# A change to a kernel

A Trainium2 kernel in raw Bass. Each change is traced through the code before it is run; then its result is given, and at the end why.

## The inputs

From the reference program:

~~~python
kernel_name = 'mk_gnn_resnorm_d4_gnn_r16_01fff4'
~~~

The reference program's inputs, by name, type and shape:

~~~text
x: float32 [6250, 128]
src: int32 [100000]
dst: int32 [100000]
edge_attr_3: float32 [100000, 3]
edge_weight: float32 [100000]
L0_gnn_W_att_w: float32 [128, 128]
L0_gnn_W_att_b: float32 [128]
L0_gnn_W1_w: float32 [128, 128]
L0_gnn_W1_b: float32 [128]
L0_gnn_W2_w: float32 [128, 128]
L0_gnn_W2_b: float32 [128]
L0_gnn_a: float32 [256, 1]
L1_gnn_Wq: float32 [128, 128]
L1_gnn_Wk: float32 [128, 128]
L1_gnn_Wv: float32 [128, 128]
L1_gnn_We: float32 [3, 4]
L1_gnn_Wo: float32 [128, 128]
L1_gnn_bo: float32 [128]
L1_gnn_Wm: float32 [256, 128]
L1_gnn_bm: float32 [128]
L2_gnn_We1: float32 [256, 64]
L2_gnn_be1: float32 [64]
L2_gnn_We2: float32 [64, 64]
L2_gnn_be2: float32 [64]
L2_gnn_Wn1: float32 [192, 128]
L2_gnn_bn1: float32 [128]
L2_gnn_Wn2: float32 [128, 128]
L2_gnn_bn2: float32 [128]
L3_gnn_W1: float32 [128, 128]
L3_gnn_b1: float32 [128]
L3_gnn_W2: float32 [128, 128]
L3_gnn_b2: float32 [128]
~~~

## The kernel

This version passes the check below. Parts that the changes do not touch are left out, as marked.

~~~python
import concourse.bass as bass
from concourse import mybir
from contextlib import ExitStack
F32 = mybir.dt.float32
BF16 = mybir.dt.bfloat16
I32 = mybir.dt.int32
U32 = mybir.dt.uint32
ALU = mybir.AluOpType
ACT = mybir.ActivationFunctionType
AX = mybir.AxisListType
P = 128
D = 128
N, E = 6250, 100000
ET = -(-E // P)
BT = 4
NT = -(-N // (P * BT)) * BT
NB = NT // BT
NP = NT * P
G = 4
RING = 4
USED = -(-N // P)
STEPS = -(-(ET + USED - 1) // (G * RING)) * G * RING
GROUPS = STEPS // G
ITERS = GROUPS // RING
SB = -(-STEPS // P)
COLS = SB * P
CG = 8
CRING = 12
CSLOTS = CG * CRING
CSTEP_GROUPS = STEPS // CG
# ... lines 31 to 36 stand in the diff
PAD_DST = 1 << 20
SORT = 8 * P
SORT_TILES = SORT
KEY_TOP = 1 << 30
KEY_BITS = 13
KEY_PAD = 511.75
SCALE = float(HD) ** -0.5
# ... lines 44 to 46 left out
    def __init__(self, eng, sem, base=0):
        self.eng, self.sem, self.base, self.n = eng, sem, base, 0
# ... lines 49 to 51 left out
    def wait(self):
        self.eng.wait_ge(self.sem, self.base + self.n)
# ... lines 54 to 63 left out
def build(nc, x, edge_i, edge_f, W_att_w, W_att_b, W1_w, W1_b, W2_w, W2_b, a_vec,
# ... lines 65 to 67 left out
    with ctx:
# ... lines 69 to 71 left out
        def sem(name, early_only=True):
            if early_only and early_sems is not None:
                early_sems.append(early.enter_context(nc.semaphore(name)))
                return early_sems[-1]
            return ctx.enter_context(nc.semaphore(name))
        def dram(name, shape):
            return nc.dram_tensor(name, shape, F32, kind="Internal").ap()
        t0 = dram("table_attention", [NP, 2 * D])
        t1 = dram("table_key_value", [NP, 2 * D])
        t2 = dram("table_edge_mlp", [NP, EH])
        rel2_dram = nc.dram_tensor("rel2_dram", [COLS * P], BF16, kind="Internal").ap()
        t3 = dram("table_gcn1", [NP, D])
        t4 = dram("table_gcn2", [NP, D])
        sorted_dram = dram("sorted_dram", [SORT_TILES, P])
        step2_slot_dram = nc.dram_tensor("step2_slot_dram", [COLS], I32, kind="Internal").ap()
        step2_node_dram = nc.dram_tensor("step2_node_dram", [COLS], I32, kind="Internal").ap()
        step_need_dram = nc.dram_tensor("step_need_dram", [COLS], I32, kind="Internal").ap()
        step2_need_dram = nc.dram_tensor("step2_need_dram", [COLS], I32, kind="Internal").ap()
        rel1_dram = nc.dram_tensor("rel1_dram", [COLS * P], BF16, kind="Internal").ap()
        step_slot_dram = nc.dram_tensor("step_slot_dram", [COLS], I32, kind="Internal").ap()
        step_node_dram = nc.dram_tensor("step_node_dram", [COLS], I32, kind="Internal").ap()
        xs = sb("x_nodes", [P, NT, D])
        acc_all = sb("acc", [P, NT + CG - BT, AW])
        acc = acc_all[:, 0:NT, :]
        tab = sb("tab", [P, NT, AW])
        arena = sb("arena", [P, NT * 3 * D // 2 + RING * G * 2 * D])
# ... lines 98 to 104 stand in the diff
        rel_rows = arena[:, LOOK2 + CSLOTS * EH:LOOK2 + CSLOTS * EH + 2 * CG * P].bitcast(BF16).rearrange("p (k e) -> p k e", k=2)
        src_t = sb("src_t", [P, COLS], I32)
        dst_score = look[:, :, :].rearrange("p t c -> p (t c)")
        dis = sb("dis", [P, NT])
        neg_max = sb("neg_max", [P, NT + G - 1])
        src_i = sb("src_i", [P, COLS], I32)
        rel = sb("rel", [P, COLS])
        ew = sb("ew", [P, COLS])
        key = sb("key", [P, SORT])
        step_node = sb("step_node", [1, COLS], I32)
        idx_now = sb("idx_now", [P, CSLOTS], I32)
        rel_now = sb("rel_now", [P, CSLOTS])
        ew_now = sb("ew_now", [P, RING * CG])
        bias_now = sb("bias_now", [P, RING, G * H])
        hot = sb("hot", [P, RING, G, P], BF16)
# ... lines 120 to 123 left out
        small = sb("small", [P, RING, 8 * G])
        junk = sb("junk", [P, 2, G * D])
        put_i = sb("put_i", [P, RING, G], I32)
        iota_i = sb("iota_i", [P, P], I32)
# ... lines 128 to 182 left out
        tabf = tab[:, :, :].rearrange("p t c -> p (t c)")
# ... lines 184 to 196 left out
        at = [0]
        def tab_rows(words, rows=P):
            at[0] += words
            return tabf[0:rows, at[0] - words:at[0]]
# ... lines 201 to 203 left out
        step2_slot, step2_offset, step2_node = (tab_rows(STEPS, 1).bitcast(I32) for _ in range(3))
        step2_need = tab_rows(CSTEP_GROUPS, 1).bitcast(I32)
        keep = NT * 3 * EH // 2
        assert at[0] <= keep
        rel2 = tabf[:, keep:keep + COLS]
        dst2_t = tabf[:, keep + COLS:keep + 2 * COLS].bitcast(I32)
        pair = [ctx.enter_context(nc.psum_tensor(f"pair{n}", [P, 1024], F32)) for n in range(4)]
        bank = [pair[n // 2][:, (n % 2) * 512:(n % 2 + 1) * 512] for n in range(8)]
        tile_rows = ringf[:, 0:2 * COLS].bitcast(I32).rearrange("p (b e r) -> p b e r", b=SB, e=2)
        tile_rows_f = ringf[:, 2 * COLS:3 * COLS]
        pad_key = tile_rows_f.rearrange("p (b r) -> p b r", b=SB)
        sort_a = hot[:, :, :, :].rearrange("p a b c -> p (a b c)").bitcast(F32)
# ... lines 216 to 219 left out
        pre_now = hot[:, :, :, :].rearrange("p a b c -> p (a b c)").bitcast(F32).rearrange("p (k u f) -> p k u f", k=2, u=CG)
        hotT8 = hotT[:, :, :].rearrange("p a b -> p (a b)").rearrange("p (k e) -> p k e", k=2)
        s2 = wide[:, :, :, :].rearrange("p a b c -> p (a b c)")[:, P:P + 2 * CG * EH].rearrange("p (k e) -> p k e", k=2)
        zeros2 = wide[0:1, :, :, :].rearrange("p a b c -> p (a b c)")[:, P + 2 * CG * EH:2 * P + 3 * CG * EH].bitcast(BF16)[:, 0:512]
        hot8 = hotf[:, :, :, :].rearrange("p a b c -> p (a b c)").rearrange("p (k u e) -> p k u e", k=2, u=CG)
        step_slot = hot[:, :, :, :].rearrange("p a b c -> p (a b c)").bitcast(I32)[0:1, 0:STEPS]
# ... lines 226 to 231 stand in the diff
        gathered = [sem(f"gathered{g}", False) for g in range(RING)]
        conv_gathered = [sem(f"conv_gathered{g}", False) for g in range(CRING)]
        conv_count = [0] * CRING
        slots_out = sem("slots_out", False)
# ... lines 236 to 240 left out
        node_out, steps_got, keys_done, tiles_done = sem("node_out"), sem("steps_got"), sem("keys_done"), sem("tiles_done")
# ... lines 242 to 247 left out
        tiles_kept = sem("tiles_kept")
# ... lines 249 to 253 left out
        rel1_b = junk[:, 1, :].bitcast(BF16)[:, 0:COLS].rearrange("p (b e) -> p b e", b=SB)
        NW = [0]
        EARLY = 4
        with nc.Block() as block:
            @block.sync
            def _(sp):
                with nc.allow_non_contiguous_dma(reason="last dst of each tile, columns of biases"):
                    sp.dma_start(last_i[:, :], edge_i[:, 2 * P - 1:2 * P].rearrange("t one -> one t")).then_inc(loaded_dst, 16)
# ... lines 262 to 264 left out
                    def row(dst, vec):
# ... lines 266 to 269 left out
                    for b in range(SB):
                        n = min(P, ET - b * P)
                        sp.dma_start(tile_rows[0:n, b, :, :].rearrange("p e r -> p (e r)"), edge_i[b * P:b * P + n, :]).then_inc(loaded_tiles, 16)
# ... lines 273 to 305 left out
                    sp.dma_start(step_node[:, :], step_node_dram.rearrange("(one s) -> one s", one=1)).then_inc(node_in, 16)
                    sp.wait_ge(slots_done, 1)
                    sp.dma_start(step_slot_dram.rearrange("(b p) -> p b", p=P), slot_i[:, :]).then_inc(slots_out, 16)
                    sp.dma_start(step_need_dram.rearrange("(b p) -> p b", p=P), need_i[:, :]).then_inc(slots_out, 16)
# ... lines 310 to 324 left out
            def _(pool):
                q_.iota(iota_i[:, :], pattern=[[1, P]], base=0, channel_multiplier=0).then_inc(iota_made, 1)
                q_.iota(part_i[:, :], pattern=[[P, SB]], base=0, channel_multiplier=1).then_inc(iota_made, 1)
                q_.iota(src_i[0:1, 0:ET], pattern=[[1, ET]], base=0, channel_multiplier=0).then_inc(iota_made, 1)
# ... lines 329 to 338 left out
                pool.wait_ge(keys_done, 1)
                for b in range(SB):
                    at = bass.IndirectOffsetOnAxis(ap=put_i[:, :, :].rearrange("p a b -> p (a b)")[:, b:b + 1].bitcast(U32), axis=0)
                    q_.indirect_dma_start(got_i[:, b, :], None, edge_i, at).then_inc(steps_got, 16)
# ... lines 343 to 348 left out
            def _(dve):
# ... lines 350 to 360 left out
                ch(v.tensor_copy(kv_row[:, :], src_i[0:1, 0:ET]))
                dve.wait_ge(loaded_dst, 16)
                ch(v.tensor_scalar(out=last_i[:, :], in0=last_i[:, :], scalar1=7, scalar2=None, op0=ALU.logical_shift_right))
                ch.wait()
                ch(v.tensor_copy(junk[0:1, :, :].rearrange("p a b -> p (a b)")[:, 0:ET], last_i[:, :]))
                ch(v.tensor_copy(iota_b[:, :], iota[:, :]))
                ch.wait()
                v.tensor_add(kv_row[:, :], kv_row[:, :], junk[0:1, :, :].rearrange("p a b -> p (a b)")[:, 0:ET]).then_inc(tile_row_done, 1)
# ... lines 369 to 372 left out
                ch(v.tensor_copy(keys[:, 512:ET], bank[1][:, 0:ET - 512]))
                ch.wait()
                for b in range(SB):
                    ch(v.scalar_tensor_tensor(out=tabf[:, b * ET:(b + 1) * ET], in0=keys[:, :], scalar=part[:, b:b + 1],
                                              in1=one_row[:, :], op0=ALU.is_lt, op1=ALU.mult,
                                              accum_out=small[:, 0, b:b + 1]))
                ch.wait()
                ch(v.tensor_scalar(out=small[:, 1, 0:SB], in0=small[:, 0, 0:SB], scalar1=float(ET - 1), scalar2=None, op0=ALU.min))
                ch.wait()
# ... lines 382 to 396 stand in the diff
                ch(v.memset(b0[:, D + 2:AW], 0.0))
                ch(v.memset(w0[:, D:AW], 0.0))
                ch.wait()
                dve.wait_ge(w_T, 1)
                ch(v.tensor_copy(w0[:, 0:D], bank[4][:, 0:D]))
# ... lines 402 to 407 left out
                dve.sem_inc(w0_made, 1)
                dve.wait_ge(loaded_tiles, 16 * SB)
                v.tensor_copy(tile_rows_f.rearrange("p (b r) -> p b r", b=SB), tile_rows[:, :, 0, :]).then_inc(tiles_ready, 1)
                ch.wait()
                ch(v.tensor_scalar(out=small[:, 0, 0:SB], in0=small[:, 2, 0:SB], scalar1=float(NT - 1), scalar2=None, op0=ALU.min))
                ch.wait()
# ... lines 414 to 421 stand in the diff
                ch(v.tensor_scalar(out=pad_key, in0=tile_rows[:, :, 1, :], scalar1=float(1 << KEY_BITS), scalar2=KEY_PAD, op0=ALU.is_ge, op1=ALU.mult))
                ch(v.tensor_copy(sign_i[:, :], part[:, 0:1]))
                ch(v.memset(key[:, COLS:SORT], KEY_PAD))
                ch(v.tensor_scalar(out=part1[:, :], in0=part[:, :], scalar1=1.0, scalar2=None, op0=ALU.add))
                ch.wait()
# ... lines 427 to 429 left out
                ch(v.tensor_tensor(out=key[:, 0:COLS], in0=key[:, 0:COLS], in1=tile_rows_f, op=ALU.max))
# ... lines 431 to 434 left out
                ch(v.tensor_scalar(out=sign[:, 0:1], in0=sign[:, 1:2], scalar1=-2.0, scalar2=1.0, op0=ALU.mult, op1=ALU.add))
# ... lines 436 to 491 left out
            def _(pe):
                pe.wait_ge(tile_row_done, 1)
                t_.matmul(bank[0][:, 0:512], ones[0:1, :], kv_row[:, 0:512], start=True, stop=True)
                t_.matmul(bank[1][:, 0:ET - 512], ones[0:1, :], kv_row[:, 512:ET], start=True, stop=True).then_inc(keys_T, 1)
# ... lines 496 to 536 left out
                pe.wait_ge(tiles_kept, 1)
# ... lines 538 to 547 left out
            def _(act):
                def turned(b):
                    act.wait_ge(x_T, b + 1)
                    if b >= 2:
                        act.wait_ge(score_mm, b - 1)
                    s_.copy(rT[:, b % 2, :], bank[4][:, :]).then_inc(xT_kept, 1)
                turned(0)
                for b in range(NB):
                    if b + 1 < NB:
                        turned(b + 1)
                    act.wait_ge(score_mm, b + 1)
                    s_.activation(dst_score[:, b * BT * P:(b + 1) * BT * P], bank[7][:, :], ACT.Identity, bias=wad[:, 1:2]).then_inc(score_kept, 1)
# ... lines 560 to 565 left out
        def place(k, g, placed, *columns):
            for now, every in columns + ((idx_now, src_i),):
                last = s_.copy(now[:, g * G:(g + 1) * G], every[:, bass.ds(k * G, G)])
            last.then_inc(placed, 1)
        def gather(pool, i, g, past, table, width, placed):
            k = i * RING + g
            pool.wait_ge(placed, k + 1)
# ... lines 573 to 575 left out
            pool.sem_inc(rounds, 1)
            for u in range(G):
                slot = g * G + u
                q_.indirect_dma_start(ring[:, slot, 0:width], None, table, bass.IndirectOffsetOnAxis(
                    ap=idx_now[:, slot:slot + 1].bitcast(U32), axis=0)).then_inc(gathered[g], 16)
# ... lines 581 to 597 left out
        def norm_stats(ch, y, var):
            ch.eng.sem_inc(rounds, 1)
# ... lines 600 to 602 left out
            ch.eng.sem_inc(rounds, 1)
# ... lines 604 to 620 left out
        l0_placed, l0_logit, l0_wide, l0_sum, l0_v, l0_p = (
            sem(f"l0_{n}") for n in ("placed", "logit", "wide", "sum", "vector", "prob"))
# ... lines 623 to 636 left out
        with nc.Block() as block:
            @block.vector
            def _(dve):
                regs = node_regs(dve, "l0_node", RING)
                now_at = [0]
                def sorting():
# ... lines 643 to 662 left out
                    def turn():
                        ch.wait()
                        turned.append((now_at[0], now, then))
                        dve.sem_inc(sort_rows, 1)
# ... lines 667 to 744 left out
                    v.tensor_tensor(out=then.rearrange("q (b p) -> q b p", **by_block), in0=last_i.rearrange("q (b p) -> q b p", **by_block),
                                    in1=iota[:, 1:1 + SORT // P].unsqueeze(2).to_broadcast([P, SORT // P, P]), op=ALU.add).then_inc(sort_last, 1)
# ... lines 747 to 763 left out
                    v.tensor_copy(put_i[:, :, :].rearrange("p a b -> p (a b)")[:, 0:SB], e).then_inc(sort_steps, 1)
# ... lines 765 to 800 left out
                    dve.sem_inc(sort_rel, 1)
# ... lines 802 to 808 left out
                def step(i, g, past, left):
                    k = i * RING + g
                    ch = Chain(dve, l0_v, 2 * k)
                    add = back(*later(i, g, -3)) if past >= 3 else lambda u: None
# ... lines 813 to 832 left out
                def back(i, g):
                    k = i * RING + g
                    nodes = nodes_of(dve, regs, g)
                    def add(u):
# ... lines 837 to 852 left out
                dve.sem_inc(l0_acc[G - 1], 2)
                load_nodes(dve, regs, 0, 0)
                unrolled(step_and_load)
                for g in range(RING - 3, RING):
                    add = back(ITERS - 1, g)
# ... lines 858 to 861 left out
            def _(pool):
                pool.wait_ge(t0_out[0], 16 * ((NB + 1) // 2))
                pool.wait_ge(t0_out[1], 16 * (NB // 2))
                for g in range(RING):
                    gather(pool, 0, g, g, t0, D + 2, l0_placed)
                with pool.Fori(1, ITERS - 3) as i:
                    for g in range(RING):
                        gather(pool, i, g, RING, t0, D + 2, l0_placed)
                pool.wait_ge(sort_steps, 1)
                pool.wait_ge(sort_written, 16)
                for b in range(SB):
                    at = bass.IndirectOffsetOnAxis(ap=put_i[:, :, :].rearrange("p a b -> p (a b)")[:, b:b + 1].bitcast(U32), axis=0)
                    q_.indirect_dma_start(key[:, b * P:(b + 1) * P], None, sorted_dram, at).then_inc(sort_got, 16)
                for k in range(LOOKED_UP, GROUPS):
                    gather(pool, k // RING, k % RING, RING, t0, D + 2, l0_placed)
            @block.sync
            def _(sp):
                sp.wait_ge(sort_rows, len(turned))
                sp.dma_start(sorted_dram.rearrange("(p t) e -> p (t e)", p=P), turned[-1][1]).then_inc(sort_written, 16)
                with nc.allow_non_contiguous_dma(reason="step tables"):
                    sp.wait_ge(sort_nodes, 1)
                    sp.dma_start(step2_node_dram.rearrange("(b p) -> p b", p=P), part_i[:, :]).then_inc(sort_out, 16)
                    sp.wait_ge(sort_slots, 1)
                    sp.dma_start(step2_slot_dram.rearrange("(b p) -> p b", p=P), slot_i[:, :]).then_inc(sort_out, 16)
                    sp.dma_start(step2_need_dram.rearrange("(b p) -> p b", p=P), need_i[:, :]).then_inc(sort_out, 16)
                sp.wait_ge(sort_rows_out, 1)
                sp.dma_start(rel2_dram.rearrange("(b p e) -> p b e", p=P, b=SB), rel_out.rearrange("p (b e) -> p b e", b=SB)).then_inc(sort_out, 16)
                sp.wait_ge(sort_out, 64)
            @block.scalar
            def _(act):
# ... lines 892 to 896 left out
                def step(i, g, past, left):
                    k = i * RING + g
                    act.wait_ge(l0_logit, k + 1)
                    s_.activation(small[:, g, 0:G], lg[:, g, 1, 0:G], ACT.Exp).then_inc(l0_p, 1)
# ... lines 901 to 915 left out
            def _(pe):
# ... lines 917 to 929 left out
                def step(i, g, past, left):
# ... lines 931 to 966 left out
        with nc.Block() as block:
            @block.vector
            def _(dve):
                ch = Chain(dve, n1_v)
                def front(b):
# ... lines 972 to 980 left out
                    v.tensor_tensor(out=n1C[b % 3], in0=n1A[b % 2], in1=xs[:, four(b), :], op=ALU.add).then_inc(n1_c, 1)
# ... lines 982 to 999 left out
                def mixed(b):
# ... lines 1001 to 1003 left out
                    v.tensor_tensor(out=flat(n1Y), in0=bank[1 + 5 * (b % 2)][:, :], in1=flat(n1C[b % 3]), op=ALU.add).then_inc(n1_mixed, 1)
# ... lines 1005 to 1127 left out
            def _(pool):
                pool.wait_ge(n1_hn, NB)
                q_.memset(acc_all[:, :, :], 0.0)
            @block.sync
            def _(sp):
                for b in range(NB):
                    sp.wait_ge(n1_kv_kept, b + 1)
                    sp.dma_start(t1.rearrange("(t p) c -> p t c", p=P)[:, four(b), :],
                                 n1KV[b % 2].rearrange("p (t c) -> p t c", t=BT)).then_inc(t1_out[b % 2], 16)
                sp.wait_ge(t1_out[0], 16 * ((NB + 1) // 2))
                sp.wait_ge(t1_out[1], 16 * (NB // 2))
# ... lines 1139 to 1145 left out
        with nc.Block() as block:
            @block.gpsimd
            def _(pool):
                pool.wait_ge(t1_out[0], 16 * ((NB + 1) // 2))
                pool.wait_ge(t1_out[1], 16 * (NB // 2))
                edge_rounds(pool, lambda i, g, past, left: gather(pool, i, g, past, t1, 2 * D, l1_placed))
            @block.sync
            def _(sp):
                def rows(k, n):
                    sp.dma_start(rel1_rows[:, n, :], rel1_dram[bass.ds(k * G * P, 2 * G * P)].partition_broadcast(P)).then_inc(l1_rel_in[n], 16)
                for n in range(2):
                    rows(2 * n, n)
                with sp.Fori(1, ITERS) as i:
                    for n in range(2):
                        sp.wait_ge(l1_hotT, i * RING + 2 * n - 2)
                        rows(i * RING + 2 * n, n)
            @block.scalar
            def _(act):
# ... lines 1164 to 1183 left out
                def weights(i, g):
# ... lines 1185 to 1187 left out
                    s_.activation(small[:, g, 2:3], small[:, (g - 1) % RING, 1:2], ACT.Exp, scale=-1.0,
                                  bias=small[:, g, 1:2]).then_inc(l1_p, 1)
                def step(i, g, past, left):
# ... lines 1191 to 1208 left out
            def _(pe):
# ... lines 1210 to 1218 left out
                def summed(i, g):
# ... lines 1220 to 1226 left out
                def step(i, g, past, left):
# ... lines 1228 to 1233 left out
                    t_.matmul(MB[:, 0:P], small[:, g, 0:1].to_broadcast([P, P]), ident[:, :], start=True, stop=True).then_inc(l1_gmB, 1)
# ... lines 1235 to 1239 left out
            def _(dve):
                regs = node_regs(dve, "l1_node")
                L1 = 5
                def add(i, g, u, nodes):
# ... lines 1244 to 1249 left out
                    else:
# ... lines 1251 to 1253 left out
                        v.scalar_tensor_tensor(out=here, in0=here, scalar=small[:, g, 2:3], in1=new,
                                               op0=ALU.mult, op1=ALU.add).then_inc(l1_acc[0], 1)
# ... lines 1256 to 1267 left out
                def step(i, g, past, left):
# ... lines 1269 to 1286 left out
                    v.reduce_max(small[:, g, 0:1], lg[:, g, 1, :], axis=AX.X).then_inc(l1_gm, 1)
# ... lines 1288 to 1303 left out
                dve.sem_inc(l1_acc[G - 1], 2)
                v.memset(small[:, RING - 1, 1:2], BIG).then_inc(l1_v, 1)
# ... lines 1306 to 1317 left out
            def _(sp):
                for used in early_sems[0::4]:
                    sp.sem_clear(used)
            @block.scalar
            def _(act):
                for used in early_sems[1::4]:
                    act.sem_clear(used)
            @block.vector
            def _(dve):
                for used in early_sems[2::4]:
                    dve.sem_clear(used)
            @block.tensor
            def _(pe):
                for used in early_sems[3::4]:
                    pe.sem_clear(used)
# ... lines 1333 to 1350 left out
        with nc.Block() as block:
            @block.vector
            def _(dve):
# ... lines 1354 to 1359 left out
                def mixed(b):
                    y = xs[:, four(b), :]
                    dve.wait_ge(n2_mm, b + 1)
                    v.tensor_tensor(out=n2A, in0=n2_mix[b % 2].rearrange("p (t d) -> p t d", t=BT),
                                    in1=bmb[:, :].unsqueeze(1).to_broadcast([P, BT, D]), op=ALU.add).then_inc(n2_mixed, 1)
# ... lines 1365 to 1369 left out
                def rest(b):
# ... lines 1371 to 1374 left out
                    v.tensor_tensor(out=n2T2[b % 2], in0=halves(b, 1), in1=be1b[:, :].unsqueeze(1).to_broadcast([P, BT, EH]),
                                    op=ALU.add).then_inc(n2_e_kept, 1)
# ... lines 1377 to 1493 left out
            def _(act):
# ... lines 1495 to 1525 left out
                s_.activation(rs[:, :, H], neg_max[:, 0:NT], ACT.Exp, scale=-1.0, bias=small[:, RING - 1, 1:2]).then_inc(n2_factor, 1)
# ... lines 1527 to 1546 left out
            def _(pool):
                pool.wait_ge(n2_agg, NB)
                q_.memset(acc_all[:, :, :], 0.0)
            @block.sync
            def _(sp):
                sp.dma_start(step2_node, step2_node_dram[0:STEPS].rearrange("(one s) -> one s", one=1)).then_inc(n2_rows, 16)
                sp.dma_start(step2_slot, step2_slot_dram[0:STEPS].rearrange("(one s) -> one s", one=1)).then_inc(n2_rows, 16)
                with nc.allow_non_contiguous_dma(reason="one entry per group of steps"):
                    sp.dma_start(step2_need, step2_need_dram[0:STEPS].rearrange("(one k u) -> one k u", one=1, u=CG)[:, :, CG - 1]).then_inc(n2_rows, 16)
                for b in range(NB):
                    sp.wait_ge(n2_e_kept, b + 1)
                    sp.dma_start(t2.rearrange("(t p) c -> p t c", p=P)[:, four(b), :], n2T2[b % 2]).then_inc(t2_out[b % 2], 16)
                sp.wait_ge(t2_out[0], 16 * ((NB + 1) // 2))
                sp.wait_ge(t2_out[1], 16 * (NB // 2))
                sp.wait_ge(n2_rows, 48)
        def conv_rounds(eng, body, groups):
            for g in range(CRING):
                body(0, g, g)
            with eng.Fori(1, groups // CRING) as i:
                for g in range(CRING):
                    body(i, g, i * CRING + g)
            for k in range(groups // CRING * CRING, groups):
                body(k // CRING, k % CRING, k)
        def count_landed(pool, k, tiles_landed):
            h = k % CRING
            pool.wait_ge(conv_gathered[h], conv_count[h] + 16 * CG * (k // CRING + 1))
            pool.sem_inc(tiles_landed, 1)
        def landed(pool, i, g, k, tiles_landed):
            if not isinstance(k, int) or k >= 2:
                h, j = (g - 2) % CRING, i - (1 if g < 2 else 0)
                pool.wait_ge(conv_gathered[h], conv_count[h] + 16 * CG * (j + 1))
                pool.sem_inc(tiles_landed, 1)
            else:
                pool.sem_inc(rounds, 1)
# ... lines 1581 to 1585 left out
        def at_least(eng, signal, k, more):
            if not isinstance(k, int) or k + more > 0:
                eng.wait_ge(signal, k + more)
        l2_landed, l2_clear = sem("l2_landed"), sem("l2_clear")
        (l2_placed, l2_hotT, l2_look, l2_pre, l2_s1, l2_s1T, l2_s1T_kept, l2_e, l2_s2, l2_same, l2_sum, l2_acc) = (
            sem(f"l2_{n}") for n in ("placed", "hotT", "look", "pre", "silu1", "silu1T", "silu1T_kept", "e", "silu2", "hot_sum", "sum", "acc"))
        l2_rel_in = [sem(f"l2_rel_in{n}") for n in range(2)]
        LB, ST, EB = bank[0:2], bank[2], bank[4]
        with nc.Block() as block:
# ... lines 1595 to 1597 left out
            def _(pool):
                def step(i, g, k):
                    pool.wait_ge(l2_placed, from_group(k, LAG))
                    landed(pool, i, g, k, l2_landed)
                    for u in range(CG):
                        slot = g * CG + u
                        if isinstance(k, int) and k == CTILE_GROUPS - 1 and u == CG // 2:
                            count_landed(pool, k - 1, l2_landed)
                        q_.indirect_dma_start(mlp_ring[:, slot * EH:(slot + 1) * EH], None, t2, bass.IndirectOffsetOnAxis(
                            ap=idx_now[:, slot:slot + 1].bitcast(U32), axis=0)).then_inc(conv_gathered[g], 16)
                pool.wait_ge(t2_out[0], 16 * ((NB + 1) // 2))
                pool.wait_ge(t2_out[1], 16 * (NB // 2))
                conv_rounds(pool, step, CTILE_GROUPS)
                count_landed(pool, CTILE_GROUPS - 1, l2_landed)
            @block.sync
            def _(sp):
                def rows(k, n):
                    sp.dma_start(rel_rows[:, n, :], rel2_dram[bass.ds(k * CG * P, 2 * CG * P)].partition_broadcast(P)).then_inc(l2_rel_in[n], 16)
                for n in range(2):
                    rows(2 * n, n)
                with sp.Fori(1, CSTEP_GROUPS // 4) as i:
                    for n in range(2):
                        sp.wait_ge(l2_hotT, i * 4 + 2 * n - 2)
                        rows(i * 4 + 2 * n, n)
            @block.scalar
            def _(act):
                def place_tiles(k, g):
                    return s_.copy(idx_now[:, g * CG:(g + 1) * CG], dst2_t[:, bass.ds(k * CG, CG)])
# ... lines 1626 to 1635 left out
                def step(i, g, k):
# ... lines 1637 to 1644 left out
                    if not isinstance(k, int) or k + LAG + 1 < CSTEP_GROUPS:
                        at_least(act, l2_same, k, LAG + 2 - CRING)
                        place_steps(k + LAG + 1, (g + LAG + 1) % CRING).then_inc(l2_placed, 1)
# ... lines 1648 to 1655 left out
            def _(pe):
# ... lines 1657 to 1667 left out
                def turn(k, g):
                    pe.wait_ge(l2_s1, k + 1)
                    at_least(pe, l2_s1T_kept, k, 0)
                    pe.sem_inc(rounds, 1)
# ... lines 1672 to 1683 left out
                def summed(k, g):
# ... lines 1685 to 1695 left out
                def step(i, g, k):
# ... lines 1697 to 1709 left out
            def _(dve):
                first = [dve.alloc_register(f"l2_node{g}") for g in range(2)]
                slots = [dve.alloc_register(f"l2_slot{u}") for u in range(CG)]
                need = [dve.alloc_register(f"l2_need{n}") for n in range(2)]
                def hot_look(i, g, k):
                    dve.wait_ge(l2_rel_in[g % 4 // 2], 16 * (k // 4 + 1) if isinstance(k, int) else 4 * k - 4 * (g % 4) + 16)
# ... lines 1716 to 1718 left out
                def before_silu(i, g, k):
# ... lines 1720 to 1723 left out
                    for u in range(CG):
                        slot = dve.snap(slots[u], min_val=0, max_val=CSLOTS - 1)
                        last = v.tensor_add(pre_now[:, g % 2, u, :], LB[g % 2][:, u * EH:(u + 1) * EH], mlp_ring[:, bass.ds(slot * EH, EH)])
                    last.then_inc(l2_pre, 1)
                def hot_sum(k, g):
                    dve.wait_ge(l2_placed, from_group(k, LAG))
# ... lines 1730 to 1732 left out
                def add(k, g):
# ... lines 1734 to 1742 left out
                def step(i, g, k):
# ... lines 1744 to 1757 left out
                add(CSTEP_GROUPS - 1, CSTEP_GROUPS - 1)
        for k in range(CTILE_GROUPS):
            conv_count[k % CRING] += 16 * CG
        (n3_xT, n3_sumT, n3_xT_kept, n3_sumT_kept, n3_h_mm, n3_h_kept, n3_mm, n3_mixed, n3_stats, n3_std, n3_factors, n3_xn, n3_xnT,
         n3_xnT_kept, n3_t_mm, n3_t_kept, t3_out, n3_v, n3_slots) = (
            sem(f"n3_{n}") for n in (
             "xT", "sumT", "xT_kept", "sumT_kept", "h_mm", "h_kept", "mm", "mixed", "stats", "std", "factors", "xn", "xnT",
             "xnT_kept", "t_mm", "t_kept", "t3_out", "vector", "slots"))
        CHUNKS = [(0, 5), (5, 10), (10, NB)]
        HIDDEN, ROOT, TABLE = range(3)
        ORDER = ([(HIDDEN, b) for b in range(6)] + [(ROOT, 0)]
                 + [step for b in range(5) for step in ((TABLE, b), (HIDDEN, 6 + b))] + [(ROOT, 1)]
                 + [step for b in range(2) for step in ((TABLE, 5 + b), (HIDDEN, 11 + b))]
                 + [(TABLE, 7), (TABLE, 8), (ROOT, 2)] + [(TABLE, b) for b in range(9, NB)])
        assert sorted(b for kind, b in ORDER if kind == HIDDEN) == list(range(NB)) == sorted(b for kind, b in ORDER if kind == TABLE)
# ... lines 1773 to 1775 left out
        with nc.Block() as block:
            @block.sync
            def _(sp):
                for b in range(NB):
                    sp.wait_ge(n3_t_kept, b + 1)
                    sp.dma_start(t3.rearrange("(t p) c -> p t c", p=P)[:, four(b), :], acc[:, four(b), 0:D]).then_inc(t3_out, 16)
                sp.wait_ge(slots_out, 32)
# ... lines 1783 to 1790 stand in the diff
                def mixed(b):
                    y = xs[:, four(b), :]
                    dve.wait_ge(n3_mm, b + 1)
                    v.tensor_tensor(out=n3A[b % 2].rearrange("p (t d) -> p t d", t=BT), in0=mix_bank[b % 2].rearrange("p (t d) -> p t d", t=BT),
                                    in1=bn2b[:, :].unsqueeze(1).to_broadcast([P, BT, D]), op=ALU.add).then_inc(n3_mixed, 1)
                    dve.wait_ge(n3_mixed, b + 1)
                    ch(v.scalar_tensor_tensor(out=y, in0=y, scalar=2.0, in1=n3A[b % 2].rearrange("p (t d) -> p t d", t=BT),
                                              op0=ALU.mult, op1=ALU.add))
# ... lines 1799 to 1812 left out
                def table_rows(b):
                    dve.wait_ge(n3_t_mm, b + 1)
                    v.tensor_tensor(out=acc[:, four(b), 0:D], in0=bank[5][:, :].rearrange("p (t d) -> p t d", t=BT),
# ... lines 1816 to 1829 left out
            def _(pe):
# ... lines 1831 to 1863 left out
                def table(b):
# ... lines 1865 to 1887 left out
            def _(act):
# ... lines 1889 to 1914 left out
                for kind, b in ORDER:
# ... lines 1916 to 1928 left out
                            ready += 1
                    else:
                        normal_turned(b)
                        if ready < known:
                            normalized(ready, [c for c in range(3) if ready < CHUNKS[c][1]][0])
# ... lines 1934 to 1956 stand in the diff
                        return s_.copy(idx_now[:, g * CG:(g + 1) * CG], src_t[:, bass.ds(k * CG, CG)])
                    def place_steps(k, g):
                        at = slice(g % RING * CG, (g % RING + 1) * CG)
                        s_.copy(rel_now[:, at], rel[:, bass.ds(k * CG, CG)])
# ... lines 1961 to 1970 stand in the diff
                    last.then_inc(placed, 1)
                    if also_act:
                        also_act()
                    conv_rounds(act, step, CSTEP_GROUPS - RING)
                @block.tensor
                def _(pe):
                    slots = [pe.alloc_register(f"{name}_slot{u}") for u in range(CG)]
                    offsets = [pe.alloc_register(f"{name}_offset{u}") for u in range(CG)]
                    need = [pe.alloc_register(f"{name}_need{n}") for n in range(2)]
                    def step(i, g, k):
                        window = pair[g % 3]
                        pe.reg_load(slots, step_slot[0:1, bass.ds(k * CG, CG)])
                        pe.reg_load(offsets, step_offset[0:1, bass.ds(k * CG, CG)])
                        pe.wait_ge(cleared, k + 1)
                        for h in range(2):
                            t_.matmul(window[:, h * 512:h * 512 + D], zeros[:, 0:P], zeros[:, 0:D], start=True, stop=False)
# ... lines 1987 to 1993 stand in the diff
                        for h in range(2):
                            last = t_.matmul(window[:, h * 512:h * 512 + 2], zeros[:, 0:P], zeros[:, 0:2], start=False, stop=True)
                        last.then_inc(summed, 1)
                    conv_rounds(pe, step, CSTEP_GROUPS)
                @block.vector
                def _(dve):
                    first = [dve.alloc_register(f"{name}_node{g}") for g in range(2)]
                    def front(k, g):
                        dve.wait_ge(placed, 1 + (max(0, k - RING + 1) if isinstance(k, int) else k - RING + 1))
                        at_least(dve, summed, k, -1)
# ... lines 2004 to 2007 left out
                        last.then_inc(hot_made, 1)
                    def back(k, g):
                        dve.reg_load([first[g % 2]], step_node[0:1, bass.ds(k * CG, 1)])
                        node = dve.snap(first[g % 2], min_val=0, max_val=NT - BT)
                        dve.wait_ge(summed, k + 1)
                        at_least(dve, added, k, 0)
                        here = acc_all[:, bass.ds(node, CG), 0:D]
                        v.tensor_add(here, here, pair[g % 3][:, :].rearrange("p (t d) -> p t d", t=CG)).then_inc(added, 1)
                        if not isinstance(k, int) or k + 3 < CSTEP_GROUPS:
                            dve.wait_ge(added, k + 1)
                            v.memset(pair[g % 3][:, :], 0.0).then_inc(cleared, 1)
                    def both(i, g, k):
                        if not isinstance(k, int) or k + 2 < CSTEP_GROUPS:
                            front(k + 2, g + 2)
                        back(k, g)
                    for n in range(3):
                        v.memset(pair[n][:, :], 0.0).then_inc(cleared, 1)
                    for k in range(2):
                        front(k, k)
# ... lines 2027 to 2033 stand in the diff
        def keep_last_bias():
            s_.copy(last_bias, bg2[:, :].unsqueeze(1).to_broadcast([P, BT, D])).then_inc(bias_kept, 1)
        def add_last_bias():
            v.wait_ge(bias_kept, 1)
            for b in range(NB):
                v.tensor_tensor(out=xs[:, four(b), :], in0=xs[:, four(b), :], in1=last_bias, op=ALU.add)
        convolution("c1", t3, t3_out, keep_last_bias, add_last_bias)
        n4_r, n4_rT, n4_rT_kept, n4_mm, n4_kept, t4_out = (
            sem(f"n4_{n}") for n in ("sum", "sumT", "reluT_kept", "mm", "kept", "t4_out"))
        n4R = [part8[n] for n in range(4)]
        turn_bank, out_bank = [bank[0], bank[1]], [bank[2], bank[3]]
        with nc.Block() as block:
            @block.vector
            def _(dve):
                def spread(b):
                    return dis[:, four(b)].unsqueeze(2).to_broadcast([P, BT, D])
                def front(b):
                    if b >= 4:
                        dve.wait_ge(n4_rT, b - 3)
                    v.tensor_tensor(out=n4R[b % 4], in0=acc[:, four(b), 0:D], in1=spread(b), op=ALU.mult).then_inc(n4_r, 1)
                for b in range(3):
                    front(b)
                for b in range(NB):
                    if b + 3 < NB:
                        front(b + 3)
                    dve.wait_ge(n4_mm, b + 1)
                    v.tensor_tensor(out=acc[:, four(b), 0:D], in0=out_bank[b % 2].rearrange("p (t d) -> p t d", t=BT),
                                    in1=spread(b), op=ALU.mult).then_inc(n4_kept, 1)
            @block.tensor
            def _(pe):
                def turn(b):
                    pe.wait_ge(n4_r, b + 1)
                    if b >= 2:
                        pe.wait_ge(n4_rT_kept, b - 1)
                    for u in range(BT):
                        last = t_.transpose(turn_bank[b % 2][:, u * P:(u + 1) * P], n4R[b % 4][:, u, :], ident[:, :])
                    last.then_inc(n4_rT, 1)
                turn(0)
                turn(1)
                for b in range(NB):
                    pe.wait_ge(n4_rT_kept, b + 1)
                    if b >= 2:
                        pe.wait_ge(n4_kept, b - 1)
                    for u in range(BT):
                        at = slice(u * P, (u + 1) * P)
                        last = t_.matmul(out_bank[b % 2][:, at], rT[:, b % 2, at], wg2[:, :], start=True, stop=True)
                    last.then_inc(n4_mm, 1)
                    if b + 2 < NB:
                        turn(b + 2)
            @block.scalar
            def _(act):
                for b in range(NB):
                    act.wait_ge(n4_rT, b + 1)
                    if b >= 2:
                        act.wait_ge(n4_mm, b - 1)
                    s_.activation(rT[:, b % 2, :], turn_bank[b % 2], ACT.Relu, bias=bg1c[:, 0:1]).then_inc(n4_rT_kept, 1)
            @block.sync
            def _(sp):
                for b in range(NB):
                    sp.wait_ge(n4_kept, b + 1)
                    sp.dma_start(t4.rearrange("(t p) c -> p t c", p=P)[:, four(b), :], acc[:, four(b), 0:D]).then_inc(t4_out, 16)
                sp.wait_ge(t4_out, 16 * NB)
# ... lines 2096 to 2127 left out
            def _(act):
                def std(b):
                    act.wait_ge(n5_var, b + 1)
                    s_.activation(n5F[b % 2][:, :, 0], n5M[b % 2][:, :, 1], ACT.Sqrt, bias=eps[:, 0:1]).then_inc(n5_std, 1)
                std(0)
                for b in range(NB):
                    if b:
                        act.wait_ge(n5_done, b)
                    if b + 1 < NB:
                        std(b + 1)
                    act.wait_ge(n5_factors, b + 1)
                    for u in range(BT):
                        t = b * BT + u
                        last = s_.activation(xs[:, t, :], xs[:, t, :], ACT.Identity, scale=n5F[b % 2][:, u, 0:1], bias=n5F[b % 2][:, u, 1:2])
                    last.then_inc(n5_done, 1)
            @block.sync
            def _(sp):
                for b in range(NB):
                    sp.wait_ge(n5_done, b + 1)
                    sp.dma_start(out.rearrange("(t p) c -> p t c", p=P)[:, four(b), :], xs[:, four(b), :]).then_inc(n5_out, 16)
                sp.wait_ge(n5_out, 16 * NB)
# ... lines 2149 to 2163 left out
              "edge_i": _np.concatenate([tiled(a["src"], 0), tiled(a["dst"], PAD_DST)], axis=1),
# ... lines 2165 to 2173 left out
~~~

## The check

Each version is built for the chip and then run in the instruction-level simulator with its race detector on. The run must end, and the outputs must be finite and agree with the reference within bounds. A version can fail by a data race, a semaphore race, a deadlock, NaN or inf, wrong values, a read of memory that it has not written, or a refusal by the build. The simulator fills memory that was never written with NaN and refuses most reads of bytes that still belong to an earlier tile. The race detector takes semaphore waits and drains, with what follows from them, as order. Queue order serves between TensorE's matmuls and transposes, except in the row-tile case below; on another engine it does not order a compute instruction's write after an earlier compute instruction's read, whatever the distance. It also counts as data races, when nothing orders them, two engines on one PSUM bank and 32-partition quadrant, reads included; two matmuls from different row tiles of one tiling mode into one bank and quadrant; and two Pool instructions in which different Q7 cores both read or both write the same 16 partitions, the cores being counted from each operand's start partition. A wait on an engine's compute instruction covers its earlier compute instructions. Most reads of SBUF or PSUM bytes last written under another tensor's name are refused, padding included.

## Change 1, to the kernel above

~~~diff
--- before.py
+++ after.py
@@ -31,6 +31,12 @@
 CTILE_GROUPS = -(-ET // CG)
 CROUNDS = CSTEP_GROUPS // CRING
 LAG = -(-(CSLOTS - CG - USED) // CG)
+SPAN = CSLOTS + 1
+LONE = ET // SPAN
+RTILE_GROUPS = -(-(ET - LONE) // CG)
+RLAG = (CSLOTS - CG - USED - LONE + 2) // CG
+assert LONE == CSTEP_GROUPS // CRING == RTILE_GROUPS // CRING and RTILE_GROUPS % CRING == 1
+assert CG * (RTILE_GROUPS - 1) + LONE <= ET
 AW = 132
 H, HD = 4, 32
 EH = 64
@@ -98,7 +104,7 @@
         look = arena[:, 0:NT * D].rearrange("p (t c) -> p t c", t=NT)
         hotT_f = arena[:, NT * D:NT * D + RING * G * P].rearrange("p (a e) -> p a e", a=RING)
         ring = arena[:, NT * 3 * D // 2:NT * 3 * D // 2 + RING * G * 2 * D].rearrange("p (s d) -> p s d", s=RING * G)
-        conv_ring = arena[:, 0:CSLOTS * D]
+        conv_ring = arena[:, 0:(CSLOTS + LONE) * D]
         LOOK2 = NT * 3 * EH // 2
         look2 = arena[:, 0:LOOK2].bitcast(BF16).rearrange("p (t c) -> p t c", t=NT)
         mlp_ring = arena[:, LOOK2:LOOK2 + CSLOTS * EH]
@@ -226,6 +232,7 @@
         step_offset = hotT[:, :, :].rearrange("p a b -> p (a b)").bitcast(I32)[0:1, 0:STEPS]
         zeros = wide[0:1, 0, :, :].rearrange("p u c -> p (u c)").bitcast(BF16)[:, 0:512]
         step_need = hot[:, :, :, :].rearrange("p a b c -> p (a b c)").bitcast(I32)[0:1, STEPS:STEPS + CSTEP_GROUPS]
+        lone_src = tabf[0:1, 0:LONE * P].bitcast(I32)
         slot_i = sb("slot_i", [P, SB], I32)
         need_i = sb("need_i", [P, SB], I32)
         rounds = sem("gather_rounds", False)
@@ -382,15 +389,26 @@
                 v.tensor_copy(put_i[:, :, :].rearrange("p a b -> p (a b)")[:, 0:SB], small[:, 1, 0:SB]).then_inc(keys_done, 1)
                 ch(v.tensor_sub(small[:, 2, 0:SB], part[:, :], small[:, 1, 0:SB]))
                 slot = small[:, 2, SB:2 * SB]
+                dense, spans, passed = small[:, 1, SB:2 * SB], small[:, 0, SB:2 * SB], small[:, 3, SB:2 * SB]
                 ch(v.tensor_copy(slot, small[:, 1, 0:SB]))
-                for m in (8 * CSLOTS, 4 * CSLOTS, 2 * CSLOTS, CSLOTS):
-                    ch.wait()
-                    ch(v.tensor_scalar(out=small[:, 3, SB:2 * SB], in0=slot, scalar1=float(m), scalar2=float(-m), op0=ALU.is_ge, op1=ALU.mult))
-                    ch.wait()
-                    ch(v.tensor_add(slot, slot, small[:, 3, SB:2 * SB]))
-                dve.wait_ge(keys_done, 1)
-                ch(v.tensor_scalar(out=need_i[:, :], in0=put_i[:, :, :].rearrange("p a b -> p (a b)")[:, 0:SB], scalar1=3, scalar2=None,
-                                   op0=ALU.logical_shift_right))
+                ch(v.memset(spans, 0.0))
+                for m in (8, 4, 2, 1):
+                    ch.wait()
+                    ch(v.tensor_scalar(out=passed, in0=slot, scalar1=float(m * SPAN), scalar2=float(m), op0=ALU.is_ge, op1=ALU.mult))
+                    ch.wait()
+                    ch(v.tensor_add(spans, spans, passed))
+                    ch(v.scalar_tensor_tensor(out=slot, in0=passed, scalar=-float(SPAN), in1=slot, op0=ALU.mult, op1=ALU.add))
+                ch.wait()
+                ch(v.tensor_sub(dense, small[:, 1, 0:SB], spans))
+                ch(v.tensor_scalar(out=passed, in0=slot, scalar1=float(CSLOTS), scalar2=None, op0=ALU.is_ge))
+                ch.wait()
+                ch(v.tensor_sub(dense, dense, passed))
+                ch(v.tensor_mul(spans, spans, passed))
+                ch.wait()
+                ch(v.tensor_copy(need_i[:, :], dense))
+                ch(v.tensor_add(slot, slot, spans))
+                ch.wait()
+                ch(v.tensor_scalar(out=need_i[:, :], in0=need_i[:, :], scalar1=3, scalar2=None, op0=ALU.logical_shift_right))
                 ch.wait()
                 v.tensor_copy(slot_i[:, :], slot).then_inc(slots_done, 1)
                 ch(v.memset(b0[:, D:D + 1], 1.0))
@@ -414,8 +432,19 @@
                 v.tensor_copy(part_i[:, :], small[:, 0, 0:SB]).then_inc(tiles_done, 1)
                 ch(v.tensor_scalar(out=small[:, 3, 0:SB], in0=small[:, 2, 0:SB], scalar1=float(P), scalar2=None, op0=ALU.mult))
                 dve.wait_ge(tiles_T, 1)
-                ch(v.tensor_copy(src_t[:, 0:512], bank[6][:, :]))
-                v.tensor_copy(src_t[:, 512:COLS], bank[7][:, 0:COLS - 512]).then_inc(tiles_kept, 1)
+                whole = 512 // SPAN
+                part_in, part_out = 512 - whole * SPAN, whole * CSLOTS
+                rest, after = CSLOTS - part_in, (whole + 1) * SPAN - 512
+                ch(v.tensor_copy(src_t[:, 0:part_out].rearrange("p (n r) -> p n r", r=CSLOTS),
+                                 bank[6][:, 0:whole * SPAN].rearrange("p (n r) -> p n r", r=SPAN)[:, :, 0:CSLOTS]))
+                ch(v.tensor_copy(src_t[:, part_out:part_out + part_in], bank[6][:, whole * SPAN:512]))
+                ch(v.tensor_copy(src_t[:, part_out + part_in:part_out + CSLOTS], bank[7][:, 0:rest]))
+                more = LONE - whole - 1
+                ch(v.tensor_copy(src_t[:, part_out + CSLOTS:LONE * CSLOTS].rearrange("p (n r) -> p n r", r=CSLOTS),
+                                 bank[7][:, after:after + more * SPAN].rearrange("p (n r) -> p n r", r=SPAN)[:, :, 0:CSLOTS]))
+                left = COLS - LONE * SPAN
+                v.tensor_copy(src_t[:, LONE * CSLOTS:LONE * CSLOTS + left],
+                              bank[7][:, after + more * SPAN:after + more * SPAN + left]).then_inc(tiles_kept, 1)
                 keys_i = key[:, 0:COLS].bitcast(I32).rearrange("p (b r) -> p b r", b=SB)
                 ch(v.tensor_scalar(out=keys_i, in0=tile_rows[:, :, 0, :], scalar1=KEY_BITS, scalar2=KEY_TOP,
                                    op0=ALU.logical_shift_left, op1=ALU.bitwise_or))
@@ -1783,8 +1812,10 @@
                 sp.dma_start(step_slot, step_slot_dram[0:STEPS].rearrange("(one s) -> one s", one=1)).then_inc(n3_slots, 16)
                 with nc.allow_non_contiguous_dma(reason="one entry per group of steps"):
                     sp.dma_start(step_need, step_need_dram[0:STEPS].rearrange("(one k u) -> one k u", one=1, u=CG)[:, :, CG - 1]).then_inc(n3_slots, 16)
+                sp.dma_start(lone_src.rearrange("one (n e) -> one n e", e=P),
+                             edge_i[0:LONE * SPAN, :].rearrange("(one n r) c -> one n r c", one=1, r=SPAN)[:, :, CSLOTS, 0:P]).then_inc(n3_slots, 16)
                 sp.wait_ge(t3_out, 16 * NB)
-                sp.wait_ge(n3_slots, 32)
+                sp.wait_ge(n3_slots, 48)
             @block.vector
             def _(dve):
                 ch = Chain(dve, n3_v)
@@ -1934,23 +1965,38 @@
                             ready += 1
                 assert ready == NB
         def convolution(name, table, table_out, also_act=None, also_dve=None):
-            placed, tiles_landed, hot_made, summed, added, cleared = (
-                sem(f"{name}_{n}") for n in ("placed", "landed", "hot", "sum", "acc", "cleared"))
+            placed, tiles_landed, hot_made, summed, added, cleared, row_in, lone_landed = (
+                sem(f"{name}_{n}") for n in ("placed", "landed", "hot", "sum", "acc", "cleared", "row_in", "lone_landed"))
             with nc.Block() as block:
                 @block.gpsimd
                 def _(pool):
                     def step(i, g, k):
-                        pool.wait_ge(placed, 1 + (max(0, k - LAG) if isinstance(k, int) else k - LAG))
+                        pool.wait_ge(placed, 1 + (max(0, k - RLAG) if isinstance(k, int) else k - RLAG))
+                        if g == 1 and not isinstance(k, int):
+                            pool.wait_ge(lone_landed, i)
                         landed(pool, i, g, k, tiles_landed)
                         for u in range(CG):
                             slot = g * CG + u
-                            if isinstance(k, int) and k == CTILE_GROUPS - 1 and u == CG // 2:
+                            if isinstance(k, int) and k == RTILE_GROUPS - 1 and u == CG // 2:
+                                pool.wait_ge(lone_landed, LONE)
                                 count_landed(pool, k - 1, tiles_landed)
                             q_.indirect_dma_start(conv_ring[:, slot * D:(slot + 1) * D], None, table, bass.IndirectOffsetOnAxis(
                                 ap=idx_now[:, slot:slot + 1].bitcast(U32), axis=0)).then_inc(conv_gathered[g], 16)
                     pool.wait_ge(table_out, 16 * NB)
-                    conv_rounds(pool, step, CTILE_GROUPS)
-                    count_landed(pool, CTILE_GROUPS - 1, tiles_landed)
+                    conv_rounds(pool, step, RTILE_GROUPS)
+                    count_landed(pool, RTILE_GROUPS - 1, tiles_landed)
+                @block.sync
+                def _(sp):
+                    at = [sp.alloc_register(f"{name}_row{u}") for u in range(CG)]
+                    sp.wait_ge(table_out, 16 * NB)
+                    for n in range(LONE):
+                        for p in range(P):
+                            if p % CG == 0:
+                                sp.reg_load(at, lone_src[0:1, n * P + p:n * P + p + CG])
+                            row = sp.snap(at[p % CG], min_val=0, max_val=NP - 1)
+                            sp.dma_start(conv_ring[p:p + 1, (CSLOTS + n) * D:(CSLOTS + n + 1) * D], table[bass.ds(row, 1), :]).then_inc(row_in, 16)
+                        sp.wait_ge(row_in, 16 * P * (n + 1))
+                        sp.sem_inc(lone_landed, 1)
                 @block.scalar
                 def _(act):
                     def place_tiles(k, g):
@@ -1961,10 +2007,10 @@
                         return s_.copy(ew_now[:, at], ew[:, bass.ds(k * CG, CG)])
                     def step(i, g, k):
                         act.wait_ge(summed, k + 1)
-                        if not isinstance(k, int) or k + LAG + 1 < CTILE_GROUPS:
-                            place_tiles(k + LAG + 1, (g + LAG + 1) % CRING)
+                        if not isinstance(k, int) or k + RLAG + 1 < RTILE_GROUPS:
+                            place_tiles(k + RLAG + 1, (g + RLAG + 1) % CRING)
                         place_steps(k + RING, g + RING).then_inc(placed, 1)
-                    for k in range(LAG + 1):
+                    for k in range(RLAG + 1):
                         place_tiles(k, k)
                     for k in range(RING):
                         last = place_steps(k, k)
@@ -1987,7 +2033,7 @@
                         pe.wait_ge(hot_made, k + 1)
                         pe.wait_ge(tiles_landed, rows_of(pe, need, step_need, k))
                         for u in range(CG):
-                            slot = pe.snap(slots[u], min_val=0, max_val=CSLOTS - 1)
+                            slot = pe.snap(slots[u], min_val=0, max_val=CSLOTS + LONE - 1)
                             offset = pe.snap(offsets[u], min_val=0, max_val=CG - 1)
                             t_.matmul(window[:, bass.ds(offset * D, D)], hot8[:, g % 2, u, :], conv_ring[:, bass.ds(slot * D, D)],
                                       start=False, stop=False)
@@ -2027,7 +2073,7 @@
                     if also_dve:
                         also_dve()
                     conv_rounds(dve, both, CSTEP_GROUPS)
-            for k in range(CTILE_GROUPS):
+            for k in range(RTILE_GROUPS):
                 conv_count[k % CRING] += 16 * CG
         last_bias = pair[3][:, 0:BT * D].rearrange("p (t d) -> p t d", t=BT)
         bias_kept = sem("bias_kept")
~~~

### Trace

1. The hunks, in order.
- Constants: ET=782, USED=49, STEPS=832, SB=7, COLS=896, CSLOTS=96, CSTEP_GROUPS=104. New: SPAN=97, LONE=8, RTILE_GROUPS=97, RLAG=33//8=4.
- `conv_ring` grows to 104 slots of `arena`.
- `lone_src` is a new view, `tabf[0:1, 0:1024]`.
- VectorE recomputes `slot_i` and `need_i` in `small`; the wait on `keys_done` goes.
- `src_t` is filled from `bank[6]` and `bank[7]` by five copies.
- The n3 block gets a third DMA on `n3_slots`, waited at 48.
- `convolution` gets `row_in`, `lone_landed`, a sync body, RLAG and RTILE_GROUPS.
- ScalarE places indices with RLAG.
- The PE `slot` bound becomes 103.
- `conv_count` advances over 97 groups.

2. Do the asserts and sizes hold? 104//12=8, 97//12=8, 97%12=1, and 8·96+8=776≤782. `arena` has 9984+4096=14080 words; `conv_ring` needs 13312. No tensor grows. Four semaphores are added; the total cannot be formed from the printed lines.

3. Slot arithmetic. For tile t in `small[:, 1, 0:SB]` the loop leaves `spans`=t//97 and `slot`=t%97.
- t=95: slot 95, dense 95.
- t=96: `passed`=1, slot 96+0, dense 95, need 11.
- t=97: spans 1, slot 0, dense 96, need 12.
- t=775: spans 7, slot 96+7=103, dense 767, need 95.
- t=781: spans 8, slot 5, dense 773, need 96.

A regular tile has dense%96 equal to its slot. Lone tile n has need 12n+11. `need` never falls as t rises, so the entry at `CG - 1` bounds its group of steps.

4. Same-engine order in that chain. Each write of `passed`, `spans`, `slot` and `dense` has a `ch.wait()` before its next read, and each rewrite follows a `ch.wait()` after the last read. `tensor_mul(spans, spans, passed)` comes one wait after `tensor_sub(dense, ..., spans)`. The shift of `need_i` is waited before the copy that raises `slots_done`. Does the removed `keys_done` wait matter? It guarded a VectorE read of `put_i`, which is gone, and the next `ch.wait()` is on later VectorE instructions, which covers the copy. The columns 7..13 of rows 0, 1 and 3 are written before they are read.

5. The `src_t` copies. whole=5, part_in=27, part_out=480, rest=69, after=70, more=2, left=120.
- `src_t[0:480]` takes `bank[6][0:485]` without each 97th column.
- `[480:507]` takes `bank[6][485:512]`.
- `[507:576]` takes `bank[7][0:69]`, tiles 512..580. Column 69 is tile 581=5·97+96 and is skipped.
- `[576:768]` takes `bank[7][70:264]`.
- `[768:888]` takes `bank[7][264:384]`.

The reads stay in the 384 columns read before, all after `tiles_T`, and `tiles_kept` sits on the last copy. Columns 888..895 are now unwritten. ScalarE's loop `Fori(1, 8)` places without a test up to k=95, so group 100, columns 800..807. That is below 888.

6. `lone_src`. The DMA takes rows 96, 193, ..., 775 of `edge_i`, columns 0:128, which are the `src` half, in contiguous runs of 512 bytes. `sp.wait_ge(n3_slots, 48)` is the total of three DMAs. SP's `reg_load` reads the same tensor `tab` in later blocks. What else lives in `tabf[0:1024]` during n3 and n4 is set in lines 184 to 196 and 201 to 203, which are left out. The printed users of `tab_rows` belong to the n2 block, which has ended.

7. The sync body. After `sp.wait_ge(table_out, 16 * NB)` it issues 128 single-row DMAs per lone slot, fp32 to fp32, DRAM to SBUF, a plain copy legal on SP. Can `row_in` be met by the wrong increments? The Trainium skill, in "DMA: Bandwidth & Descriptors", warns that DMAs in flight on one semaphore can fill each other's count. Here the waits are 2048, 4096, ..., 16384, each the total of everything issued, and round n+1 is issued only after the wait. A semaphore ceiling: the Trainium skill does not say. `lone_landed` has a single incrementer. Slots 96..103 are written once per convolution, so nothing is overwritten inside the block.

8. Is a lone slot read before it lands? `rows_of` is left out; as the count of landed groups it must be need+1 for regular tiles, so lone tile n needs `tiles_landed` ≥ 12n+12. That increment counts group 12n+11 and is issued at pool step k=12n+13, that is i=n+1, g=1. There `pool.wait_ge(lone_landed, i)` stands just before `landed`. The loop i=1..7 covers n=0..6. For n=7, group 95 is counted at k=96, u=4, after `pool.wait_ge(lone_landed, LONE)`. The chain is DMA, `row_in`, `lone_landed`, `tiles_landed`, matmul.

9. Ring overwrite with RLAG=4. Pool group k waits `placed` ≥ k−3, which ScalarE raises after `summed` ≥ k−4. Steps below 8k−32 are then done. Group k overwrites dense tiles up to 8(k−12)+7=8k−89. The first remaining step s uses tile ≥ s−48 ≥ 8k−80, dense ≥ 8k−88, since spans+passed ≤ 8. At k=12 the bound is tile 16 against overwritten 0..7; at k=96 it is tile 688, dense 681, against 672..679. The margin holds, by one in the worst case.

10. `idx_now`. Group k is placed in ScalarE step k−5, which leaves `placed` at k−3, the value the pool waits for; groups 0..4 are placed before the first increment. Step j overwrites the indices of group j−7. `summed` ≥ j+1 implies need ≥ (8j+7−48−8)>>3 = j−7, so that group's gathers have completed.

11. Deadlock? PE group k needs at most group k counted, at pool step k+2, which needs `summed` ≥ k−2. The pool's highest wait is `placed` ≥ 93, and ScalarE reaches 101. SP depends only on the table. The counts: steps 2..96 give 95, the two `count_landed` calls bring 97, and need+1 peaks at 97. `conv_count` adds nine rounds to slot 0 and eight to the others, matching the gathers issued. Group 96 reads tiles 776..783, the same columns the old group 97 read.

12. Weighing. No printed line yields a fault. The riskiest new access is PE's read of `conv_ring` slots 96..103, closed by `pool.wait_ge(lone_landed, i)` and `pool.wait_ge(lone_landed, LONE)`. The open points lie in lines left out: other tenants of `tabf[0:1024]` or of `arena[12288:13312]`, the semaphore total, and the builder's handling of 1024 `snap` calls on SP in each convolution. The forecast is that this version passes.

Verdict before the run: it passes the check (chance of passing: 66 in 100).

### Result

The version passed the check. It also gave the right result on a Trainium2 chip.

## Why change 1 passed

A near version read memory that it had not written, or went out of bounds:

~~~text
RuntimeError: Attempt to read data for sbuf tensor src_t (id: 10) accessed memory that's uninitialized
~~~

From that version to this one:

~~~diff
--- before.py
+++ after.py
@@ -443,5 +443,5 @@
                 ch(v.tensor_copy(src_t[:, part_out + CSLOTS:LONE * CSLOTS].rearrange("p (n r) -> p n r", r=CSLOTS),
                                  bank[7][:, after:after + more * SPAN].rearrange("p (n r) -> p n r", r=SPAN)[:, :, 0:CSLOTS]))
-                left = RTILE_GROUPS * CG - LONE * CSLOTS
+                left = COLS - LONE * SPAN
                 v.tensor_copy(src_t[:, LONE * CSLOTS:LONE * CSLOTS + left],
                               bank[7][:, after + more * SPAN:after + more * SPAN + left]).then_inc(tiles_kept, 1)
~~~

The weakest place was the repacked `src_t`, which ScalarE reads further ahead than the pool gathers. The gathers use RTILE_GROUPS=97 groups, columns 0..775. But `place_tiles(k + RLAG + 1, ...)` is guarded by `not isinstance(k, int) or k + RLAG + 1 < RTILE_GROUPS`, and inside `Fori` k is not an int, so the bound is skipped. `conv_rounds(act, step, CSTEP_GROUPS - RING)` has 100 groups, so `Fori(1, 8)` runs to k=95 and copies group 100, columns 800..807.

`left = COLS - LONE * SPAN` is 896−776=120, so the last copy fills columns 768..887 and covers that read. The near version had `left = RTILE_GROUPS * CG - LONE * CSLOTS`, 776−768=8, which fills only to 775. The message names `src_t` but no instruction; it is likely the copy at k=92, group 97, columns 776..783. The check's rule decides it: a ScalarE copy like this one may not read unwritten SBUF memory, even if the values are never used. No gather consumes groups 97..100, so the result on a chip would likely be unharmed (not run). Before the change, two copies filled all 896 columns.

The lone slots 96..103 are ordered by `pool.wait_ge(lone_landed, i)` and `pool.wait_ge(lone_landed, LONE)` ahead of the `tiles_landed` increments.

The trace in hindsight. The forecast was right. Step 5 decided it: columns written to 887 against the unguarded read to 807, the margin the near version lost. Step 11 is false in "Group 96 reads tiles 776..783, the same columns the old group 97 read": the tiles match, but the `src_t` columns are 768..775 against the old 776..783. Step 8 rested on `rows_of`, which is left out, and step 6 on unseen tenants of `tabf`. The pass settles the doubts on those tenants, on `arena[12288:13312]`, the semaphore total and the 1024 `snap` calls in each convolution. Step 12 ranked the lone slots riskiest, not `src_t`.

To carry over. When a change repacks an index table and alters a look-ahead such as RLAG, compute the highest column read inside the dynamic loop, where an `isinstance(k, int)` bound does not apply, and compare it with the last column written. The count of groups consumed is not that bound.
